# A change to a kernel

A Trainium2 kernel in raw Bass. Each change is traced through the code before it is run; then its result is given, and at the end why.

## The inputs

From the reference program:

~~~python
kernel_name = 'mk_decoder_postln_d2_seqx_r8_714a7e'
~~~

The reference program's inputs, by name, type and shape:

~~~text
x: float32 [8, 128, 256]
ctx_2048: float32 [8, 128, 256]
fside_S2_0: float32 [128]
L0_attn_w_qkv: float32 [256, 6144]
L0_attn_w_o: float32 [2048, 256]
L0_xattn_ssm_kernel: float32 [16, 256]
L0_xattn_D: float32 [16]
L0_ffn_gate: float32 [256, 32]
L0_ffn_gate_up_proj: float32 [32, 256, 192]
L0_ffn_down_proj: float32 [32, 96, 256]
L1_attn_wq: float32 [256, 256]
L1_attn_wk: float32 [64, 256]
L1_attn_wv: float32 [64, 256]
L1_attn_wo: float32 [256, 256]
L1_xattn_k: float32 [16, 256]
L1_ffn_Wg: float32 [704, 256]
L1_ffn_Wu: float32 [704, 256]
L1_ffn_Wd: float32 [256, 704]
L1_ffn_Wr: float32 [8, 256]
L1_ffn_Ag: float32 [8, 16, 256]
L1_ffn_Bg: float32 [8, 704, 16]
L1_ffn_Au: float32 [8, 16, 256]
L1_ffn_Bu: float32 [8, 704, 16]
L1_ffn_Ad: float32 [8, 16, 704]
L1_ffn_Bd: float32 [8, 256, 16]
~~~

## The kernel

This version passes the check below. Parts that the changes do not touch are left out, as marked.

~~~python
from contextlib import ExitStack
import concourse.bass as bass
from concourse import mybir
F32 = mybir.dt.float32
F32R = mybir.dt.float32r
BF16 = mybir.dt.bfloat16
U32 = mybir.dt.uint32
ALU = mybir.AluOpType
ACT = mybir.ActivationFunctionType
AX = mybir.AxisListType.X
P = 128
B, S, D = 8, 128, 256
DK = D // P
TOK = B * S
HALF = TOK // 2
# ... lines 16 to 18 left out
NE0, TOP0, INTER = 32, 4, 96
NB0 = NE0 * INTER // P
# ... lines 21 to 28 left out
A_WO = 3 * DK * P
C_DOWN = 2 * DK * P
F_BASE = 2 * DK * P
F_WD = F_BASE
F_AD = F_WD + D
# ... lines 34 to 38 left out
R_GATE, R_WR, R_AG, R_AU = 0, NE0, NE0 + NE1, NE0 + NE1 + P
R_COLS = R_AU + P
Q_W, Q_WS, K_W, K_WS, V_W, O_W = 0, D, 2 * D, 3 * D, 4 * D, 4 * D + NKV * HD
Q_COLS = O_W + D
# ... lines 43 to 45 left out
CONST_COLS = C_IOTA + NE0
GATE, UP = (2, 0), (3, 1)
def count(value):
    return max(value, 0) if isinstance(value, int) else value
# ... lines 50 to 56 stand in the diff
    with eng.Fori(1, n // 2 - 1) as i:
        body(2 * i, 0)
        body(2 * i + 1, 1)
    body(n - 2, 0)
    body(n - 1, 1)
def decoder_layers(nc, x_nat, x_t, ctx_t, w_attn0, wo_attn0, toep0, skip0, w_res, w_moe, w_down0, sel3, w_attn1, toep1, bias1,
                   w_ffn1, w_low, sel_low, w_bd, consts, out):
    with ExitStack() as ctx:
        def sb(name, shape, dt=F32):
            return ctx.enter_context(nc.sbuf_tensor(name, shape, dt))
        def sem(name):
            return ctx.enter_context(nc.semaphore(name))
        bank = ctx.enter_context(nc.psum_tensor("bank", [P, 8, 512], F32))
        xN = sb("xN", [P, B, D])
        rN = sb("rN", [P, B, D])
        xT = sb("xT", [P, DK, TOK])
        xTh = sb("xTh", [P, DK, TOK], F32R)
        xTl = sb("xTl", [P, DK, TOK], F32R)
# ... lines 75 to 78 left out
        bd = sb("bd", [P, D])
        ring = sb("ring", [P, 2, A_WO])
        outring = sb("outring", [P, 2, D])
# ... lines 82 to 106 left out
        with ExitStack() as last_stage:
# ... lines 108 to 116 left out
            wd1 = sb_last("wd1", [P, FB, D])
        with ExitStack() as first_stages:
# ... lines 119 to 121 left out
            HTh = sb_first("HTh", [P, 2, HALF])
            HTl = sb_first("HTl", [P, 2, HALF])
# ... lines 124 to 133 left out
        def take(cols, fresh=False):
            if fresh:
                cut[0] = 0
            a = arena[:, cut[0]:cut[0] + cols]
            cut[0] += cols
            assert cut[0] <= limit[0]
            return a
        QT = take(2 * TOK, True).rearrange("p (s t) -> p s t", s=2)
        KT = take(2 * TOK).rearrange("p (s t) -> p s t", s=2)
        VT = take(2 * TOK).rearrange("p (s t) -> p s t", s=2)
        VTc = take(TOK)
        E = take(TOK)
        outh = sb("outh", [P, 2, D], F32R)
        outl = sb("outl", [P, 2, D], F32R)
# ... lines 148 to 151 left out
        oT = take(2 * TOK, True).rearrange("p (l b s) -> p l b s", l=2, b=B)
        kv = take(4 * 512).rearrange("p (s m n) -> p s m n", s=2, m=2)
        prod = take(2 * 512).rearrange("p (s n) -> p s n", s=2)
        bx1 = take(2 * TOK).rearrange("p (l b s) -> p l b s", l=2, b=B)
        bx1v = take(2 * TOK).rearrange("p (l b s) -> p l b s", l=2, b=B)
        skr = take(2 * B * CH).rearrange("p (l n) -> p l n", l=2)
        toep = sb("toep", [P, 4, D])
        dskip = sb("dskip", [P, CH])
# ... lines 160 to 166 stand in the diff
        hit = take(B * NE0).rearrange("p (b e) -> p b e", b=B)
        rw = take(B * NE0).rearrange("p (b e) -> p b e", b=B)
        rwT = sb("rwT", [P, TOK], BF16)
        rw3 = sb("rw3", [P, B, 3, NE0], BF16)
        sel = sb("sel", [P, NB0 * P], BF16)
        selstage = take(NB0 * P)
        logitT = take(2 * S)
# ... lines 174 to 176 left out
        wqh, wql = (VTch, VTcl), (Eh, El)
        limit[0] = ARENA - 4 * TOK
        TC = take(4 * TOK, True).rearrange("p (w r b t) -> p w r b t", w=2, r=2, b=B)
        TS = take(4 * TOK).rearrange("p (w r b t) -> p w r b t", w=2, r=2, b=B)
        ke = take(4 * 512).rearrange("p (s q t) -> p s q t", s=4, q=REP)
        Pe = take(4 * 512).rearrange("p (s n) -> p s n", s=4)
# ... lines 183 to 215 left out
        vl_done = sem("vl_done")
        ones_done = sem("ones_done")
        wo_hi = sem("wo_hi")
# ... lines 219 to 224 stand in the diff
        ln_var = sem("ln_var")
        ln_sd = sem("ln_sd")
# ... lines 227 to 229 left out
        xt_high = sem("xt_high")
        xt_psum = sem("xt_psum")
        xt_act = sem("xt_act")
        xt_hl = sem("xt_hl")
# ... lines 234 to 251 left out
        rwt_done = sem("rwt_done")
        g_done = sem("g_done")
        u_done = sem("u_done")
        r_done = sem("r_done")
        silu_done = sem("silu_done")
        gu_done = sem("gu_done")
        h_done = sem("h_done")
        down_done = sem("down_done")
# ... lines 260 to 319 left out
        sp_settled = sem("sp_settled")
        ad_in = [sem("ad_in0"), sem("ad_in1")]
        ring_in = [sem("ring_in0"), sem("ring_in1")]
        toep_in = [sem("toep_in0"), sem("toep_in1"), sem("toep_in2"), sem("toep_in3")]
        lowraw_in = [sem("lowraw_in0"), sem("lowraw_in1")]
        outring_in = [sem("outring_in0"), sem("outring_in1")]
        block = ctx.enter_context(nc.Block())
        @block.sync
        def _(sp):
            sp.dma_start(xT[:], x_t.rearrange("(k p) t -> p k t", p=P)).then_inc(xt_in, 16)
            def load_attn0(h, slot):
                sp.wait_ge(w_split, count(h - 1))
                settle(sp, sp_settled)
                sp.dma_start(ring[:, slot, 0:A_WO], w_attn0[h, :, :]).then_inc(ring_in[slot], 16)
                sp.wait_ge(wo_split, count(h - 1))
                settle(sp, sp_settled)
                sp.dma_start(outring[:, slot, :], wo_attn0[h, :, :]).then_inc(outring_in[slot], 16)
# ... lines 337 to 350 left out
            with sp.Fori(1, NH // 2) as i:
                load_attn0(2 * i, 0)
                load_attn0(2 * i + 1, 1)
            def load_toep(src, layer, h, slot):
                sp.wait_ge(conv_done, count(2 * (CH * layer + h - 3)))
# ... lines 356 to 368 stand in the diff
                    sp.wait_ge(adp_done, f - 1)
                sp.dma_start(ring[:, slot, 0:F_BASE], w_ffn1[f, :, 0:F_BASE]).then_inc(ring_in[slot], 16)
                sp.dma_start(ring[:, slot, F_BASE:F_RING], w_ffn1[f, :, F_AD:F_AD + P]).then_inc(ad_in[slot], 16)
            def load_low(f, slot):
                if f == 2:
                    sp.wait_ge(low_split, 4)
                elif f > 2:
                    sp.wait_ge(stack_lo, 2 * (f - 2))
# ... lines 377 to 384 stand in the diff
            sp.wait_ge(ot_psum, 4)
# ... lines 386 to 394 stand in the diff
            load_low(0, 0)
            with sp.Fori(1, CH // 4) as i:
# ... lines 397 to 402 left out
            sp.dma_start(wd1[:], w_ffn1[:, :, F_WD:F_WD + D].rearrange("f p d -> p f d")).then_inc(wd_in, 16)
# ... lines 404 to 406 left out
            for j, done in ((1, ln_x0), (0, ln_x1)):
                sp.wait_ge(done, 6 * B // 2)
                half = slice(j * B // 2, (j + 1) * B // 2)
# ... lines 410 to 412 left out
        def _(pool):
            def split_attn0(h, slot):
                pool.wait_ge(ring_in[slot], 8 * (h - slot) + 16)
                pool.wait_ge(proj_done, count(6 * (h - 1)))
                settle(pool, pool_settled)
                if isinstance(h, int) and h == 0:
                    pool.wait_ge(hi_first, 1)
                else:
                    pool.tensor_copy(ringh[:, slot, :], ring[:, slot, 0:A_WO]).then_inc(hi_done, 1)
                    pool.wait_ge(hi_done, h)
                pool.tensor_tensor(ringl[:, slot, :], ring[:, slot, 0:A_WO], ringh[:, slot, :].bitcast(F32),
                                   ALU.subtract).then_inc(w_split, 1)
            split_attn0(0, 0)
            split_attn0(1, 1)
            with pool.Fori(1, NH // 2) as i:
                split_attn0(2 * i, 0)
                split_attn0(2 * i + 1, 1)
            def split_moe(n, slot):
                pool.wait_ge(ring_in[slot], 8 * (NH + n - slot) + 16)
# ... lines 432 to 435 left out
                settle(pool, pool_settled)
                pool.tensor_copy(ringh[:, slot, 0:C_DOWN], ring[:, slot, 0:C_DOWN]).then_inc(hi_done, 1)
                pool.wait_ge(hi_done, NH + n)
                pool.tensor_tensor(ringl[:, slot, 0:C_DOWN], ring[:, slot, 0:C_DOWN],
                                   ringh[:, slot, 0:C_DOWN].bitcast(F32), ALU.subtract).then_inc(w_split, 1)
            def conv_products(layer, h, slot, left, right):
                pool.wait_ge(conv_done, count(2 * (CH * layer + h - 1)))
                for m in range(DK):
# ... lines 444 to 446 left out
                    pool.tensor_tensor(o, a, c, ALU.mult).then_inc(kv_done, 1)
# ... lines 448 to 464 left out
            for k in range(DK):
                ins = pool.tensor_copy(wqh[k][:], wq1[:, k, 0:4 * D])
            ins.then_inc(wq_hi, 1)
            pool.wait_ge(wq_hi, 1)
            for k in range(DK):
                pool.tensor_tensor(wql[k][:], wq1[:, k, 0:4 * D], wqh[k][:].bitcast(F32), ALU.subtract)\
                    .then_inc(wq_split, 1)
            pool.wait_ge(sel_in, 16)
            pool.tensor_copy(sel[0:3 * NE0, :], selstage[0:3 * NE0, :]).then_inc(const_conv, 1)
            pool.tensor_copy(causalb[:], cst[:, C_CAUSAL:C_CAUSAL + P]).then_inc(const_conv, 1)
            pool.tensor_copy(identb[:], ident).then_inc(const_conv, 1)
# ... lines 476 to 481 stand in the diff
            ins.then_inc(ag_hi, 1)
            pool.wait_ge(ag_hi, 1)
            for k in range(DK):
                ins = pool.tensor_tensor(agl[:, k, :], wres[:, k, R_AG:R_AG + 2 * P], agh[:, k, :].bitcast(F32),
                                         ALU.subtract)
            ins.then_inc(wres_split, 1)
            hq = cst[:, C_HQ:C_HQ + REP].unsqueeze(2).broadcast_to([P, REP, S])
            def rotate(w, r, j):
                n = 4 * j + 2 * w + r
                pool.wait_ge(rope_done, 2 * n + 2)
                b = slice(4 * j, 4 * j + 4)
                pool.tensor_tensor(TC[:, w, r, b, :], TC[:, w, r, b, :], TS[:, w, r, b, :], ALU.add)\
                    .then_inc(rot_done, 1)
            def spread(b, r):
# ... lines 496 to 499 left out
                pool.tensor_tensor(ke[:, n % 4, :, :], TC[:, 1, r, b, :].unsqueeze(1).broadcast_to([P, REP, S]), hq,
                                   ALU.mult).then_inc(ke_done, 1)
# ... lines 502 to 517 left out
            for m in range(DK):
                ins = pool.tensor_tensor(bx1[:, m, :, :], cT[:, m, :, :], bb, ALU.mult)
# ... lines 520 to 539 left out
            def split_ffn1(f, slot):
                pool.wait_ge(ring_in[slot], 8 * (NH + NB0 + f - slot) + 16)
                if f >= 2:
                    pool.wait_ge(up1_done, 2 * VAR * (f - 2) + 2)
                pool.tensor_copy(ringh[:, slot, 0:F_BASE], ring[:, slot, 0:F_BASE]).then_inc(hi_done, 1)
                pool.wait_ge(hi_done, NH + NB0 + f)
                pool.tensor_tensor(ringl[:, slot, 0:F_BASE], ring[:, slot, 0:F_BASE],
                                   ringh[:, slot, 0:F_BASE].bitcast(F32), ALU.subtract).then_inc(w_split, 1)
# ... lines 548 to 557 left out
            def stack_weights(f, slot):
# ... lines 559 to 564 left out
                for q in range(2):
                    pool.wait_ge(stack_hi, 2 * f)
                    low = bstk[P // 2:P, slot, q * NE1 * P:(q + 1) * NE1 * P]
                    pool.tensor_tensor(low, lowraw[P // 2:P, slot, q * NE1 * P:(q + 1) * NE1 * P], low.bitcast(F32),
                                       ALU.subtract).then_inc(stack_lo, 1)
# ... lines 570 to 576 left out
        def _(act):
            act.wait_ge(ring_in[0], 16)
            act.activation(ringh[:, 0, :], ring[:, 0, 0:A_WO], ACT.Copy).then_inc(hi_first, 1)
# ... lines 580 to 596 left out
            def high_e(h, j):
                act.wait_ge(en_done, 2 * h + j + 1)
                act.wait_ge(csum_done, count(2 * (h - 1) + j + 1))
                half = slice(j * HALF, (j + 1) * HALF)
                act.activation(Eh[:, half], E[:, half], ACT.Copy).then_inc(eh_done, 1)
            def high_v(h, j):
                act.wait_ge(vc_done, 2 * h + j + 1)
                act.wait_ge(out0_done, h)
                half = slice(j * HALF, (j + 1) * HALF)
                act.activation(VTch[:, half], VTc[:, half], ACT.Copy).then_inc(vh_done, 1)
            def high_out(n, slot, used, at):
                act.wait_ge(outring_in[slot], 8 * (n - slot) + 16)
                act.wait_ge(used, at)
                act.activation(outh[:, slot, :], outring[:, slot, :], ACT.Copy).then_inc(wo_hi, 1)
# ... lines 611 to 626 left out
            for j in range(2):
                evac_q(0, 0, j)
# ... lines 629 to 642 stand in the diff
                    act.activation(xN[:, b, :], rN[:, b, :], ACT.Identity, bias=shift[:, i:i + 1],
                                   scale=rstd[:, b:b + 1]).then_inc(ln_x0, 1)
                deviations(1 - lead)
                if not turn:
                    return
                for n, (k, j) in enumerate(((0, 0), (1, 0), (0, 1), (1, 1))):
                    act.wait_ge(xt_psum, 4 * layer_norm + n + 1)
                    act.activation(xT[:, k, j * HALF:(j + 1) * HALF], bank[:, 2 * k + j, :], ACT.Copy)\
                        .then_inc(xt_act, 1)
                    if high:
                        act.activation(xTh[:, k, j * HALF:(j + 1) * HALF], bank[:, 2 * k + j, :], ACT.Copy)\
                            .then_inc(xt_high, 1)
# ... lines 655 to 662 left out
            norm_and_turn(0)
            for h in range(4, CH):
                skip_diagonal(h)
            norm_and_turn(1, high=True)
            def silu(i):
                act.wait_ge(g_done, i + 1)
                if i >= 2:
                    act.wait_ge(gu_done, i - 1)
                act.activation(SG[:, i % 2, :], bank[:, 3 * (i % 2), :], ACT.Silu).then_inc(silu_done, 1)
            def high_half(i):
                act.wait_ge(h_done, i + 1)
                if i >= 2:
                    act.wait_ge(down_done, i - 1)
                act.activation(HTh[:, i % 2, :], HT[:, i % 2, :], ACT.Copy).then_inc(hh_done, 1)
            def high_down(n):
                if n < 2:
                    high_out(NH + n, n % 2, out0_banks, 4)
                else:
                    high_out(NH + n, n % 2, down_done, 2 * (n - 1))
            silu(0)
            act.wait_ge(lt_psum, 1)
# ... lines 684 to 709 stand in the diff
                    act.wait_ge(weighed, t // 4 - 1)
                act.activation(PT[:, t % 8, :], bank[:, 6 + t % 2, :], ACT.Copy).then_inc(turned_out, 1)
# ... lines 712 to 731 left out
            norm_and_turn(3)
            norm_and_turn(4, high=True)
# ... lines 734 to 758 left out
        def _(dve):
# ... lines 760 to 785 left out
            def recip(h, j):
# ... lines 787 to 790 left out
                dve.tensor_tensor(e, e, rinv[:, 4 * j:4 * j + 4].unsqueeze(2).broadcast_to([P, 4, S]), ALU.mult)\
                    .then_inc(en_done, 1)
            def low_e(h, j):
                dve.wait_ge(eh_done, 2 * h + j + 1)
                half = slice(j * HALF, (j + 1) * HALF)
                dve.tensor_tensor(El[:, half], E[:, half], Eh[:, half].bitcast(F32), ALU.subtract)\
                    .then_inc(el_done, 1)
            def low_v(h, j):
                dve.wait_ge(vh_done, 2 * h + j + 1)
                half = slice(j * HALF, (j + 1) * HALF)
                dve.tensor_tensor(VTcl[:, half], VTc[:, half], VTch[:, half].bitcast(F32), ALU.subtract)\
                    .then_inc(vl_done, 1)
            def low_out(n, slot):
                dve.wait_ge(wo_hi, n + 1)
                dve.tensor_tensor(outl[:, slot, :], outring[:, slot, :], outh[:, slot, :].bitcast(F32), ALU.subtract)\
                    .then_inc(wo_split, 1)
            def scale_v(h, slot, j):
# ... lines 808 to 810 left out
                dve.tensor_tensor(VTc[:, j * HALF:(j + 1) * HALF], bank[:, 2 + j, :],
                                  VT[:, slot, j * HALF:(j + 1) * HALF], ALU.mult).then_inc(vc_done, 1)
# ... lines 813 to 827 left out
                scale_v(h, slot, 1)
                low_v(h, 1)
# ... lines 830 to 839 stand in the diff
                    dve.wait_ge(ln_x0, 4 * layer_norm)
                def add(q):
                    dve.wait_ge(produced, steps[q])
                    return dve.tensor_tensor(rN[:, 2 * q:2 * q + 2, :],
                                             bank[:, first_bank + q, :].rearrange("p (b d) -> p b d", b=2),
                                             xN[:, 2 * q:2 * q + 2, :], ALU.add)
# ... lines 846 to 853 stand in the diff
                    link(ins)
                    half = slice(4 * j, 4 * j + 4)
                    dve.tensor_scalar(ve[:, half], mv[:, half, 1], EPS, None, ALU.add).then_inc(ln_var, 1)
                    if j == lead:
                        link(dve.tensor_scalar(nmean[:], mv[:, half, 0], -1.0, None, ALU.mult))
                def deviation_inverse(j):
                    half = slice(4 * j, 4 * j + 4)
                    dve.wait_ge(ln_sd, 2 * layer_norm + (j != lead) + 1)
                    link(dve.reciprocal(rstd[:, half], sd[:, half]))
# ... lines 863 to 877 stand in the diff
                deviation_inverse(1 - lead)
# ... lines 879 to 885 stand in the diff
                    half = slice(j * HALF, (j + 1) * HALF)
                    dve.tensor_tensor(xTl[:, k, half], xT[:, k, half], xTh[:, k, half].bitcast(F32), ALU.subtract)\
                        .then_inc(xt_hl, 1)
            norm(0, out0_banks, [1, 2, 3, 4])
            def conv_reduce(layer, h, slot, gate):
                for l in range(DK):
# ... lines 892 to 895 left out
                    dve.tensor_tensor(prod[:, l, :].rearrange("p (b j i) -> p b j i", b=B, j=CI),
                                      bank[:, 2 * slot + l, :].rearrange("p (b j i) -> p b j i", b=B, j=CI),
                                      g, ALU.mult).then_inc(prod_done, 1)
# ... lines 899 to 909 left out
            norm(1, ot_psum, [1, 2, 3, 4])
            for j in range(2):
                split_x(0, j)
            def chosen(values, n, top, mask, scratch, between=None):
                for b in range(B):
# ... lines 915 to 929 stand in the diff
                        link(dve.tensor_tensor(mask, mask, scratch, ALU.add))
            dve.wait_ge(logit_done, 1)
            lg = bank[:, 4, 0:B * NE0].rearrange("p (b e) -> p b e", b=B)
            link(dve.tensor_reduce(m1[:], lg, AX, ALU.max))
            dve.tensor_tensor(e0, lg, m1[:].unsqueeze(2).broadcast_to([P, B, NE0]), ALU.subtract)\
                .then_inc(logits_shifted, 1)
# ... lines 936 to 951 stand in the diff
            gated(0)
            dve.wait_ge(logits_exp, 1)
            chosen(e0, NE0, TOP0, hit, rest, gated)
            link(dve.tensor_tensor(rw, hit, e0, ALU.mult))
            link(dve.tensor_reduce(s1[:], rw, AX, ALU.add))
            link(dve.reciprocal(r1[:], s1[:]))
            link(dve.tensor_tensor(rw, rw, r1[:].unsqueeze(2).broadcast_to([P, B, NE0]), ALU.mult))
            link(dve.tensor_copy(rw3[:, :, 0, :], rw))
# ... lines 960 to 993 stand in the diff
            for j in range(2):
                for w in range(2):
                    for r in range(2):
                        if (j, w, r) == (0, 1, 0):
                            split_x(1, 1)
                        for t, (dst, table) in enumerate(((TC, cos), (TS, sin))):
                            n = 8 * j + 4 * w + 2 * r + t
                            dve.wait_ge(qkv_psum, n + 1)
                            dve.tensor_tensor(dst[:, w, r, 4 * j:4 * j + 4, :],
                                              bank[:, QKV_BANKS[n % 4], :].rearrange("p (b t) -> p b t", b=4),
                                              table, ALU.mult).then_inc(rope_done, 1)
# ... lines 1005 to 1008 left out
            def norm_y(n):
# ... lines 1010 to 1014 left out
                dve.tensor_tensor(to, y[:, :, :, 0:HD], yr[:].unsqueeze(3).broadcast_to([P, REP, NKV // 2, HD]), ALU.mult)\
                    .then_inc(yn_done, 1)
            for t in range(B * NKV):
# ... lines 1018 to 1023 left out
                dve.tensor_tensor(Pe[:, t % 4, :].rearrange("p (q s) -> p q s", q=REP), sc,
                                  mx1[:, t % 4, :].unsqueeze(2).broadcast_to([P, REP, S]), ALU.subtract)\
# ... lines 1026 to 1031 left out
            norm(3, wo_done, [1, 2, 3, 4])
# ... lines 1033 to 1068 left out
            def low_input(n):
                dve.wait_ge(a_hi, n + 1)
                dve.tensor_tensor(ahl[:, n % 2, 1, :], bank[:, n, :], ahl[:, n % 2, 0, :].bitcast(F32),
                                  ALU.subtract).then_inc(a_lo, 1)
# ... lines 1073 to 1101 left out
            def gated(f, e, c):
                k = 2 * (VAR * f + e) + c
                if e == 0:
                    if c == 0:
                        h = later[f]
                    else:
                        if f >= 2:
                            dve.wait_ge(f_wd, f - 1)
                        h = HB[:, f % 2, :]
                else:
                    n = NE1 * f + e - 1
                    if n >= 6:
                        dve.wait_ge(f_adp, 2 * ((n - 6) // EH) + c + 1)
                    h = HF[:, c, n % 6, :]
                dve.wait_ge(f_silu, k + 1)
                dve.wait_ge(up1_done, k + 1)
                dve.tensor_tensor(h, bank[:, UP[c], :], SF[:, c, :], ALU.mult).then_inc(f_mul, 1)
# ... lines 1119 to 1124 left out
            for c in range(2):
                dve.wait_ge(wt_evac, c + 1)
                dve.tensor_tensor(HB[:, c, :], bank[:, 6 + c, :], SF[:, c, :], ALU.mult).then_inc(dw_done, 1)
            norm(5, bd_done, [3, 4, 1, 2], first_bank=2, lead=1)
        @block.tensor
        def _(pe):
            halves = [slice(0, HALF), slice(HALF, TOK)]
# ... lines 1132 to 1160 left out
            def out_products(o, xh, xl, wh, wl, first, final):
                pe.matmul(o, xh, wh, start=first, stop=False, skip_group_check=True)
                pe.matmul(o, xl, wh, start=False, stop=False, skip_group_check=True)
                return pe.matmul(o, xh, wl, start=False, stop=final, skip_group_check=True)
# ... lines 1165 to 1200 left out
            def turn(layer_norm, batches=range(B)):
                for b in batches:
                    pe.wait_ge(ln_x1 if b >= 4 else ln_x0, 4 * layer_norm + b % 4 + 1)
# ... lines 1204 to 1226 left out
            def turn_back():
                for b in range(B):
                    for l in range(DK):
                        ins = pe.transpose(bank[:, 4 + b // 2, (b % 2) * D + l * P:(b % 2) * D + (l + 1) * P],
# ... lines 1231 to 1233 left out
            def conv_layer(layer):
                for h in range(4):
                    conv(layer, h, h)
                with pe.Fori(1, CH // 4) as i:
# ... lines 1238 to 1243 left out
            turn(1)
            pe.wait_ge(wres_in, 16)
            def logits():
                pe.wait_ge(xt_act, 8)
                for k in range(DK):
                    for g in range(4):
                        ins = pe.matmul(bank[32 * g:32 * (g + 1), 6, 0:2 * S], wres[:, k, R_GATE:R_GATE + NE0],
                                        xT[:, k, 2 * g * S:2 * (g + 1) * S], start=(k == 0), stop=(k == DK - 1))
                ins.then_inc(lt_psum, 1)
            def turn_logits():
                pe.wait_ge(lt_evac, 1)
                to = bank[:, 4, 0:B * NE0].rearrange("p (g i e) -> p i g e", g=4, i=2)
# ... lines 1256 to 1258 left out
            def turn_router():
                pe.wait_ge(rw3_done, 1)
                pe.wait_ge(const_conv, 3)
                rwt = bank[0:3 * NE0, 5, :].bitcast(BF16)
                for b in range(B):
# ... lines 1264 to 1272 stand in the diff
                else:
# ... lines 1274 to 1334 stand in the diff
            pe.wait_ge(wq1_in, 16)
            for j in range(2):
                for w in range(2):
                    for r in range(2):
                        if (j, w, r) == (0, 1, 0):
                            turn(2, range(B // 2, B))
                        for t in range(2):
# ... lines 1342 to 1358 stand in the diff
                for k in range(DK):
                    ins = pe.matmul(bank[:, 6, b * NKV * HD:(b + 1) * NKV * HD], xT[:, k, b * S:(b + 1) * S],
# ... lines 1361 to 1365 left out
            def scores1(n):
# ... lines 1367 to 1376 left out
                for t in (2 * n, 2 * n + 1):
                    rows = slice(32 * (t % 4), 32 * (t % 4) + 32)
# ... lines 1379 to 1434 left out
            for n in range(4):
                pe.wait_ge(xt_hl, 10 + 2 * (n % 2))
# ... lines 1437 to 1465 left out
            pe.wait_ge(xt_hl, 12)
# ... lines 1467 to 1499 left out
            def between(f, slot, e):
                if e in (1, 2) and f > 0:
                    down_ranks(f - 1, 1 - slot, 1, e - 1)
                if e == 3:
                    pe.wait_ge(wd_in, 16)
                    pe.wait_ge(f_mul, 2 * VAR * f + 2)
                if e in (3, 4, 7, 8):
                    b = {3: 4, 4: 5, 7: 6, 8: 7}[e]
                    ins = down_base(f, b, HB[:, f % 2, :])
                    if b == 7:
                        ins.then_inc(f_wd, 1)
                if e in (5, 6):
                    down_ranks(f, slot, 0, e - 5)
            def ffn1(f, slot):
                for e in range(VAR):
                    for c in range(2):
# ... lines 1516 to 1523 left out
                        elif f < FB - 1:
                            if c == 0:
                                pe.wait_ge(w_split, NH + NB0 + f + 2)
# ... lines 1527 to 1529 left out
            pe.wait_ge(w_split, NH + NB0 + 1)
# ... lines 1531 to 1552 left out
def kernel(**inputs):
# ... lines 1554 to 1566 left out
    w_moe = gu.transpose(3, 2, 0, 1, 4).reshape(NB0, P, C_DOWN)
# ... lines 1568 to 1626 left out
~~~

## The check

Each version is built for the chip and then run in the instruction-level simulator with its race detector on. The run must end, and the outputs must be finite and agree with the reference within bounds. A version can fail by a data race, a semaphore race, a deadlock, NaN or inf, wrong values, a read of memory that it has not written, or a refusal by the build. The simulator fills memory that was never written with NaN and refuses most reads of bytes that still belong to an earlier tile.

## Change 1, to the kernel above

~~~diff
--- before.py
+++ after.py
@@ -50,7 +50,11 @@
 def settle(eng, sem):
     eng.sem_inc(sem, 1)
 QKV_BANKS = (4, 5, 0, 2)
-EXPERT_ORDER = list(range(2 * NB0 - 4)) + [2 * NB0 - 4, 2 * NB0 - 2, 2 * NB0 - 3, 2 * NB0 - 1]
+LAG = 6
+NP0 = 2 * NB0
+DOWN_ORDER = list(range(NP0 - 4)) + [NP0 - 4, NP0 - 2, NP0 - 3, NP0 - 1]
+POOL_LOWS = DOWN_ORDER[NP0 - 4:]
+ROUTE_BANKS = {NP0 - 5: 0, NP0 - 4: 3, NP0 - 3: 2, NP0 - 2: 0, NP0 - 1: 3}
 def two_at_a_time(eng, n, body):
     body(0, 0)
     body(1, 1)
@@ -160,7 +164,7 @@
         diag = sb("diag", [P, 4, P])
         bias_bc = sb("bias_bc", [P, S])
         SG = take(2 * 512, True).rearrange("p (s n) -> p s n", s=2)
-        H1 = take(4 * 512).rearrange("p (s n) -> p s n", s=4)
+        H1 = take(LAG * 512).rearrange("p (s n) -> p s n", s=LAG)
         HT = take(2 * 512).rearrange("p (s n) -> p s n", s=2)
         e0 = take(B * NE0).rearrange("p (b e) -> p b e", b=B)
         rest = take(B * NE0).rearrange("p (b e) -> p b e", b=B)
@@ -219,6 +223,7 @@
         wo_split = sem("wo_split")
         hh_done = sem("hh_done")
         hl_done = sem("hl_done")
+        hl_pool = sem("hl_pool")
         out0_done = sem("out0_done")
         out0_banks = sem("out0_banks")
         sum_done = sem("sum_done")
@@ -356,13 +361,12 @@
                 settle(sp, sp_settled)
                 flat = src[h, :, :]
                 sp.dma_start(toep[:, slot, :], flat).then_inc(toep_in[slot], 16)
-            def load_moe(n, slot):
+            def load_moe(n):
                 sp.wait_ge(w_split, NH + n - 1)
-                settle(sp, sp_settled)
-                sp.dma_start(ring[:, slot, 0:C_DOWN], w_moe[n, :, :]).then_inc(ring_in[slot], 16)
+                sp.dma_start(ring[:, n % 2, 0:C_DOWN], w_moe[n, :, :]).then_inc(ring_in[n % 2], 16)
+            def load_down(n):
                 sp.wait_ge(wo_split, NH + n - 1)
-                settle(sp, sp_settled)
-                sp.dma_start(outring[:, slot, :], w_down0[n, :, :]).then_inc(outring_in[slot], 16)
+                sp.dma_start(outring[:, n % 2, :], w_down0[n, :, :]).then_inc(outring_in[n % 2], 16)
             def load_ffn1(f, slot):
                 sp.wait_ge(w_split, NH + NB0 + f - 1)
                 if f >= 2:
@@ -377,8 +381,9 @@
                 sp.dma_start(lowraw[:, slot, :], w_low[f, :, :]).then_inc(lowraw_in[slot], 16)
             for h in range(4):
                 load_toep(toep0, 0, h, h)
-            load_moe(0, 0)
-            load_moe(1, 1)
+            for n in range(2):
+                load_moe(n)
+                load_down(n)
             with sp.Fori(1, CH // 4) as i:
                 for slot in range(4):
                     load_toep(toep0, 0, 4 * i + slot, slot)
@@ -386,9 +391,11 @@
             sp.dma_start(selstage[0:3 * NE0, :], sel3).then_inc(sel_in, 16)
             for h in range(4):
                 load_toep(toep1, 1, h, h)
-            with sp.Fori(1, NB0 // 2) as i:
-                load_moe(2 * i, 0)
-                load_moe(2 * i + 1, 1)
+            for n in range(2, NB0 + 3):
+                if n < NB0:
+                    load_moe(n)
+                if n >= 5:
+                    load_down(n - 3)
             load_ffn1(0, 0)
             load_ffn1(1, 1)
             sp.dma_start(lowraw[:, 1, :], sel_low).then_inc(sel_low_in, 16)
@@ -476,6 +483,10 @@
             with pool.Fori(1, NB0 // 2) as i:
                 split_moe(2 * i, 0)
                 split_moe(2 * i + 1, 1)
+            for k in range(NP0 - 4, NP0):
+                pool.wait_ge(hh_done, k + 1)
+                pool.tensor_tensor(HTl[:, k % 2, :], HT[:, k % 2, :], HTh[:, k % 2, :].bitcast(F32), ALU.subtract)\
+                    .then_inc(hl_pool, 1)
             pool.wait_ge(wres_in, 16)
             for k in range(DK):
                 ins = pool.tensor_copy(agh[:, k, :], wres[:, k, R_AG:R_AG + 2 * P])
@@ -629,14 +640,12 @@
             for j in range(2):
                 evac_v(0, 0, j)
             two_at_a_time(act, NH, head)
-            def norm_and_turn(layer_norm, turn=True, high=False, lead=0, between=None):
+            def norm_and_turn(layer_norm, turn=True, high=False, lead=0):
                 def deviations(j):
                     half = slice(j * B // 2, (j + 1) * B // 2)
                     act.wait_ge(ln_var, 2 * layer_norm + (j != lead) + 1)
                     act.activation(sd[:, half], ve[:, half], ACT.Sqrt).then_inc(ln_sd, 1)
                 deviations(lead)
-                if between:
-                    between()
                 act.wait_ge(ln_scale, layer_norm + 1)
                 for i in range(B // 2):
                     b = lead * B // 2 + i
@@ -684,26 +693,20 @@
             act.activation(logitT, bank[:, 6, 0:2 * S], ACT.Copy).then_inc(lt_evac, 1)
             act.wait_ge(logits_shifted, 1)
             act.activation(e0, e0, ACT.Exp).then_inc(logits_exp, 1)
-            for i in range(1, 2 * NB0 - 4):
+            for i in range(1, NP0):
                 silu(i)
-                if i >= 3:
-                    high_half(i - 3)
-                if i % 2 == 0:
-                    high_down(i // 2 - 1)
-            silu(44)
-            high_half(41)
-            high_down(21)
+                if i >= LAG:
+                    high_half(i - LAG)
+                if i % 2 == 1 and i >= 5:
+                    high_down((i - 5) // 2)
             high_half(42)
-            silu(45)
+            high_down(22)
             high_half(43)
             high_half(44)
-            high_down(22)
-            silu(46)
-            high_half(45)
             high_down(23)
-            high_half(46)
-            silu(47)
-            norm_and_turn(2, high=True, between=lambda: high_half(47))
+            for k in range(45, NP0):
+                high_half(k)
+            norm_and_turn(2, high=True)
             def evac_pt(t):
                 act.wait_ge(turned, t + 1)
                 if t >= 8:
@@ -830,10 +833,7 @@
             evac_k(0, 0, 0)
             evac_k(0, 0, 1)
             two_at_a_time(dve, NH, head)
-            def norm(layer_norm, produced, steps, first_bank=4, lead=0, between=(None,) * 4):
-                def other(n):
-                    if between[n]:
-                        between[n]()
+            def norm(layer_norm, produced, steps, first_bank=4, lead=0, apart=False):
                 if layer_norm == 0:
                     dve.wait_ge(x_in, 16)
                 if layer_norm > 0:
@@ -846,8 +846,6 @@
                 def statistics(j):
                     for b in range(4 * j, 4 * j + 4):
                         ins = dve.bn_stats(st[:, b, :], rN[:, b, :])
-                    if j == lead:
-                        other(0)
                     link(ins)
                     for b in range(4 * j, 4 * j + 4):
                         ins = dve.bn_aggr(mv[:, b, :], st[:, b, :])
@@ -863,15 +861,12 @@
                 add(2 * lead)
                 link(add(2 * lead + 1))
                 statistics(lead)
-                if between[1]:
-                    other(1)
-                else:
+                if not apart:
                     add(2 - 2 * lead)
                     link(add(3 - 2 * lead))
                 deviation_inverse(lead)
                 dve.tensor_tensor(shift[:], nmean[:], rstd[:, 4 * lead:4 * lead + 4], ALU.mult).then_inc(ln_scale, 1)
-                if between[1]:
-                    other(2)
+                if apart:
                     add(2 - 2 * lead)
                     link(add(3 - 2 * lead))
                 statistics(1 - lead)
@@ -879,7 +874,6 @@
                 for b in range(4 - 4 * lead, B - 4 * lead):
                     dve.tensor_scalar(xN[:, b, :], rN[:, b, :], mv[:, b, 0:1], rstd[:, b:b + 1],
                                       ALU.subtract, ALU.mult).then_inc(ln_x1, 1)
-                other(3)
             def split_x(n_split, j):
                 for k in range(DK):
                     dve.wait_ge(xt_high, 4 * n_split + 2 * j + k + 1)
@@ -915,15 +909,17 @@
                     ins = dve.max(top8[:, b, :], values[:, b, :])
                 link(ins)
                 for b in range(B):
-                    if b == B // 2 and between:
-                        between(1)
                     ins = dve.max_index(idx8[:, b, :], top8[:, b, :], values[:, b, :])
+                if between:
+                    between(1)
                 link(ins)
                 link(dve.tensor_copy(idxf[:], idx8[:]))
                 iota = cst[:, C_IOTA:C_IOTA + n].unsqueeze(1).broadcast_to([P, B, n])
                 for r in range(top):
-                    if r == 2 and between:
+                    if r == 1 and between:
                         between(2)
+                    if r == 3 and between:
+                        between(3)
                     at = idxf[:, :, r:r + 1].broadcast_to([P, B, n])
                     link(dve.tensor_tensor(scratch if r else mask, iota, at, ALU.is_equal))
                     if r:
@@ -936,16 +932,22 @@
             def gated(i):
                 dve.wait_ge(silu_done, i + 1)
                 dve.wait_ge(u_done, i + 1)
-                dve.tensor_tensor(H1[:, i % 4, :], bank[:, 1, :], SG[:, i % 2, :], ALU.mult).then_inc(gu_done, 1)
-            def routed(i):
-                dve.wait_ge(r_done, i + 1)
-                dve.wait_ge(gu_done, i + 1)
-                if i >= 2:
-                    dve.wait_ge(hl_done, i - 1)
-                dve.tensor_tensor(HT[:, i % 2, :], bank[:, 2, :], H1[:, i % 4, :], ALU.mult).then_inc(h_done, 1)
-            def low_half(i):
-                dve.wait_ge(hh_done, i + 1)
-                dve.tensor_tensor(HTl[:, i % 2, :], HT[:, i % 2, :], HTh[:, i % 2, :].bitcast(F32), ALU.subtract)\
+                if i >= LAG:
+                    dve.wait_ge(h_done, i - LAG + 1)
+                dve.tensor_tensor(H1[:, i % LAG, :], bank[:, 1, :], SG[:, i % 2, :], ALU.mult).then_inc(gu_done, 1)
+            def routed(k):
+                p = DOWN_ORDER[k]
+                dve.wait_ge(r_done, k + 1)
+                dve.wait_ge(gu_done, p + 1)
+                if k - 2 >= NP0 - 4:
+                    dve.wait_ge(hl_pool, k - 2 - (NP0 - 4) + 1)
+                elif k >= 2:
+                    dve.wait_ge(hl_done, k - 1)
+                dve.tensor_tensor(HT[:, k % 2, :], bank[:, ROUTE_BANKS.get(k, 2), :], H1[:, p % LAG, :], ALU.mult)\
+                    .then_inc(h_done, 1)
+            def low_half(k):
+                dve.wait_ge(hh_done, k + 1)
+                dve.tensor_tensor(HTl[:, k % 2, :], HT[:, k % 2, :], HTh[:, k % 2, :].bitcast(F32), ALU.subtract)\
                     .then_inc(hl_done, 1)
             def low_down(n):
                 low_out(NH + n, n % 2)
@@ -960,34 +962,29 @@
             link(dve.tensor_tensor(rest, rw, rw3[:, :, 0, :], ALU.subtract))
             link(dve.tensor_copy(rw3[:, :, 1, :], rest))
             dve.tensor_tensor(rw3[:, :, 2, :], rest, rw3[:, :, 1, :], ALU.subtract).then_inc(rw3_done, 1)
+            gated(4)
             dve.wait_ge(rwt_psum, 1)
             dve.tensor_copy(rwT[0:3 * NE0, :], bank[0:3 * NE0, 5, :].bitcast(BF16)).then_inc(rwt_done, 1)
-            for i in range(3, 2 * NB0 - 4):
+            gated(5)
+            for i in range(LAG, NP0):
+                routed(i - LAG)
                 gated(i)
-                routed(i - 3)
-                low_half(i - 3)
-                if i % 2 == 1:
-                    low_down((i - 3) // 2)
-            gated(44)
-            routed(41)
-            low_half(41)
+                low_half(i - LAG)
+                if i % 2 == 0:
+                    low_down((i - 6) // 2)
+            low_down(21)
             routed(42)
+            routed(43)
             low_half(42)
-            low_down(21)
-            gated(45)
-            routed(43)
+            low_down(22)
             low_half(43)
             routed(44)
-            low_half(44)
-            low_down(22)
             routed(45)
-            gated(46)
-            low_half(45)
             low_down(23)
             routed(46)
-            low_half(46)
-            norm(2, down_done, [2 * NB0 - 2] * 2 + [2 * NB0] * 2,
-                 between=(lambda: gated(47), lambda: routed(47), lambda: low_half(47), lambda: split_x(1, 0)))
+            routed(47)
+            norm(2, down_done, [NP0 - 2] * 2 + [NP0] * 2, apart=True)
+            split_x(1, 0)
             dve.wait_ge(wq1_in, 16)
             cos = cst[:, C_COS:C_COS + P].unsqueeze(1).broadcast_to([P, 4, S])
             sin = cst[:, C_SIN:C_SIN + P].unsqueeze(1).broadcast_to([P, 4, S])
@@ -1264,9 +1261,8 @@
                     ins = pe.transpose(rwt[:, b * S:(b + 1) * S], rw3[:, b, :, :].rearrange("p c e -> p (c e)"),
                                        identb[:])
                 ins.then_inc(rwt_psum, 1)
-                pe.wait_ge(rwt_done, 1)
             def gates(i):
-                n, j = EXPERT_ORDER[i] // 2, EXPERT_ORDER[i] % 2
+                n, j = i // 2, i % 2
                 pe.wait_ge(w_split, NH + n + 1)
                 if i < 2:
                     pe.wait_ge(xt_hl, 2 + 2 * i)
@@ -1274,61 +1270,61 @@
                     pe.wait_ge(silu_done, i - 1)
                 split_product(bank[:, 3 * (i % 2), :], n % 2, 0, j).then_inc(g_done, 1)
             def ups(i):
-                n, j = EXPERT_ORDER[i] // 2, EXPERT_ORDER[i] % 2
+                n, j = i // 2, i % 2
                 if i == 0:
                     pe.wait_ge(xt_hl, 4)
                 else:
                     pe.wait_ge(gu_done, i)
                 split_product(bank[:, 1, :], n % 2, DK * P, j).then_inc(u_done, 1)
-            def routes(i):
-                n, j = EXPERT_ORDER[i] // 2, EXPERT_ORDER[i] % 2
-                if i >= 1:
-                    pe.wait_ge(h_done, i)
-                pe.matmul(bank[:, 2, :], sel[0:3 * NE0, n * P:(n + 1) * P], rwT[0:3 * NE0, halves[j]],
+            def routes(k):
+                n, j = DOWN_ORDER[k] // 2, DOWN_ORDER[k] % 2
+                if k in ROUTE_BANKS and k < NP0 - 3:
+                    pe.wait_ge(silu_done, k + 4)
+                elif k in ROUTE_BANKS:
+                    pe.wait_ge(h_done, k - 2)
+                elif k >= 1:
+                    pe.wait_ge(h_done, k)
+                pe.matmul(bank[:, ROUTE_BANKS.get(k, 2), :], sel[0:3 * NE0, n * P:(n + 1) * P], rwT[0:3 * NE0, halves[j]],
                           start=True, stop=True).then_inc(r_done, 1)
-            def downs(i):
-                n, j = EXPERT_ORDER[i] // 2, EXPERT_ORDER[i] % 2
+            def downs(k):
+                n, j = DOWN_ORDER[k] // 2, DOWN_ORDER[k] % 2
                 pe.wait_ge(wo_split, NH + n + 1)
-                pe.wait_ge(hl_done, i + 1)
+                if k >= NP0 - 4:
+                    pe.wait_ge(hl_pool, k - (NP0 - 4) + 1)
+                else:
+                    pe.wait_ge(hl_done, k + 1)
                 for b in range(4 * j, 4 * j + 4):
                     t = slice((b % 4) * S, (b % 4 + 1) * S)
-                    ins = out_products(bank[:, 4 + b // 2, (b % 2) * D:(b % 2 + 1) * D], HTh[:, i % 2, t], HTl[:, i % 2, t],
+                    ins = out_products(bank[:, 4 + b // 2, (b % 2) * D:(b % 2 + 1) * D], HTh[:, k % 2, t], HTl[:, k % 2, t],
                                        outh[:, n % 2, :], outl[:, n % 2, :], n == 0 and b % 2 == 0, n == NB0 - 1)
                 ins.then_inc(down_done, 1)
             gates(0)
             logits()
             ups(0)
             turn_logits()
-            for i in range(1, 2 * NB0 - 4):
+            for i in range(1, LAG):
                 gates(i)
                 ups(i)
-                if i == 3:
-                    turn_router()
-                if i >= 3:
-                    routes(i - 3)
-                if i >= 4:
-                    downs(i - 4)
-            gates(44)
-            ups(44)
-            routes(41)
-            downs(40)
+            turn_router()
+            for i in range(LAG, NP0):
+                gates(i)
+                if i == LAG:
+                    pe.wait_ge(rwt_done, 1)
+                routes(i - LAG)
+                ups(i)
+                if i > LAG:
+                    downs(i - LAG - 1)
             routes(42)
-            gates(45)
-            ups(45)
+            downs(41)
             routes(43)
-            downs(41)
             routes(44)
             downs(42)
-            gates(46)
             routes(45)
             downs(43)
-            ups(46)
+            routes(46)
             downs(44)
-            routes(46)
+            routes(47)
             downs(45)
-            gates(47)
-            ups(47)
-            routes(47)
             downs(46)
             downs(47)
             turn(2, range(B // 2))
@@ -1342,17 +1338,19 @@
                             n = 8 * j + 4 * w + 2 * r + t
                             if n >= 4:
                                 pe.wait_ge(rope_done, n - 3)
-                            pe.wait_ge(xt_hl, 6 + 2 * j)
                             if n == 2:
                                 pe.wait_ge(xt_act, 10)
                             col = ((Q_W, Q_WS), (K_W, K_WS))[w][t]
+                            o = bank[:, QKV_BANKS[n % 4], :]
+                            c = slice(col + r * P, col + (r + 1) * P)
                             for k in range(DK):
                                 pe.wait_ge(wq_split, k + 1)
-                                c = slice(col + r * P, col + (r + 1) * P)
-                                o = bank[:, QKV_BANKS[n % 4], :]
+                                pe.wait_ge(xt_high, 5 + 2 * j + k)
                                 pe.matmul(o, wqh[k][:, c], xTh[:, k, halves[j]], start=(k == 0), stop=False)
-                                pe.matmul(o, wqh[k][:, c], xTl[:, k, halves[j]], start=False, stop=False)
-                                ins = pe.matmul(o, wql[k][:, c], xTh[:, k, halves[j]], start=False, stop=(k == DK - 1))
+                                pe.matmul(o, wql[k][:, c], xTh[:, k, halves[j]], start=False, stop=False)
+                            for k in range(DK):
+                                pe.wait_ge(xt_hl, 5 + 2 * j + k)
+                                ins = pe.matmul(o, wqh[k][:, c], xTl[:, k, halves[j]], start=False, stop=(k == DK - 1))
                             ins.then_inc(qkv_psum, 1)
             pe.wait_ge(xt_act, 12)
             for b in range(B):
~~~

### Trace

1. Hunks in order.
   - `LAG = 6`, `DOWN_ORDER`, `ROUTE_BANKS` replace `EXPERT_ORDER`; `POOL_LOWS` is new.
   - `H1` grows from 4 to 6 slots of 512 in the arena, and later takes shift by 1024 columns.
   - Semaphore `hl_pool` is new.
   - SP: `load_moe` is split from `load_down`, unrolled, without `settle`.
   - Pool: four low halves (k = 44..47) write `HTl`.
   - ACT and DVE: `silu`, `high_half`, `high_down`, `gated`, `routed`, `low_half`, `low_down` are reordered; `norm` takes `apart`; `chosen` places `between` differently.
   - PE: gates and ups run in plain order; routes use banks 2, 0, 3; downs lag by 7; Q/K products take the low input last.

2. Space. The MoE takes are SG 0-1024, H1 1024-4096, HT 4096-5120, e0/rest/hit/rw 5120-6144, selstage (24*128 = 3072) 6144-9216, logitT 9216-9472. The next phase takes 4096+4096+2048+2048 = 12288 under `ARENA - 4 * TOK`, so 9472 columns lie well below that. Does the moved selstage DMA hit live data? It covers part of bx1 (5120-7168) and all of bx1v (7168-9216). The DMA waits `ot_psum` 4, the turn-back of the finished convolution. logitT lands where skr began, but is written after norm 1. No live reader is printed.

3. SP. `load_moe(n)` waits `w_split` NH+n-1, so split n-2 has read the slot. `load_down(n)` waits `wo_split` NH+n-1, so `low_out` of n-2 has read it, and `high_out` before that through `wo_hi`. One DMA per slot semaphore is outstanding at each reuse. The loop n = 2..26 issues loads 2..23 and downs 2..23. Without `settle`, the waits are constants, as in `load_ffn1`. Could SP block? `load_down(n)` needs `low_down(n-2)`, at DVE i = 2n+2, and holds back `load_moe(n+4)`, first needed by gates(2n+8). There is slack.

4. Start. DVE does gated(0), then gated(1), (2), (3) inside `chosen`; with top = 4, r reaches 3. gated(4) follows `rw3_done`, then the wait on `rwt_psum`. PE ups(5) waits `gu_done` 5, met by gated(4), then `turn_router` runs. No cycle. `between(1)` sits before `link(ins)`, but `ins` is still the last `max_index`, so the increment stays with its producer. Bank 5 is rewritten by downs(0) only after PE waited `rwt_done` at i = 6.

5. Middle trip, i = 20. PE: gates(20), routes(14) waiting `h_done` 14, ups(20), downs(13). DVE: routed(14), gated(20) waiting `h_done` 15, low_half(14), low_down(7). gated(20) writes H1 slot 2, last read by routed(14): the wait covers it. ACT: silu(20), high_half(14) waiting `down_done` 13, that is downs(12), the last reader of that HTh slot. high_down(7) at ACT i = 19 waits `down_done` 12, downs(11), issued at PE i = 18. downs(14) at PE i = 21 needs `wo_split` of tile 7, produced at DVE i = 20. Progress holds.

6. Tail counts. The DVE loop ends with routed(41), low_half(41), low_down(20); 21, 22, 23 follow once each. ACT ends with high_half(41), high_down(21), then 42, 22, 43, 44, 23, 45..47. `hl_done` reaches 44, `hl_pool` 4. routed(45) waits `hl_done` 44; routed(46) waits `hl_pool` 1, the Pool read of HT for k = 44; routed(47) waits 2. HT reuse is ordered.

7. Does Pool overwrite `HTl` under PE? Pool k = 44 waits `hh_done` 45; high_half(44) waited `down_done` 43, so downs(42) has finished with slot 0. k = 45 to 47 repeat this with 44, 45, 46. PE reads after `hl_pool` 1..4. Operands are in SBUF, legal for GpSimd, and the subtraction matches `ringl`'s form.

8. Route banks. routes(43) to bank 0 waits `silu_done` 47: silu(46) was bank 0's last reader. routes(44) to bank 3 waits 48: silu(47). routes(45), bank 2, waits `h_done` 43: routed(42). routes(46), bank 0, waits 44: routed(43). routes(47), bank 3, waits 45: routed(44). All readers are covered; each product starts its own bank, as the Trainium skill's PSUM page requires with `first_mm`.

9. Is the tail circular? routes(42) needs `h_done` 42; downs(41) needs `hl_done` 42; high_down(22) needs `down_done` 42. routed(42), routed(43), low_half(42), low_down(22), low_half(43) follow. downs(42) needs `hl_done` 43 and tile 21; high_half(44) then has `down_done` 43. downs(43) gives 44 to high_down(23). downs(44) needs `hl_pool` 1 and tile 22; routes(47) has `h_done` 45; downs(45) needs tile 23 and `hl_pool` 2. high_half(46) and (47) get `down_done` 45 and 46. Every wait has an earlier source.

10. `DOWN_ORDER` ends 44, 46, 45, 47: half 0 of tiles 22 and 23, then half 1. `down_done` 46 therefore completes banks 4 and 5, and 48 completes 6 and 7, matching norm's steps. H1 slot `p % LAG` follows p: 42..47 occupy six distinct slots. With `apart`, the second adds wait 48 after `ln_scale`; ACT sends `ln_sd` after high_half(47), which needs `h_done` 48, from routed(47), and `down_done` 46.

11. Q/K. Norm 2 raises `xt_high` to 5, 6 for half 0 and 7, 8 for half 1; `5 + 2 * j + k` fits, as does `xt_hl`. Does the lost early `xt_hl` wait expose a bank? Bank 4/5 adds precede `ln_x0`. Bank 0 at n = 2: its second ACT read is xTh(0,0), count 5. Bank 2 at n = 3: count 6, already waited at n = 0, k = 1. At j = 1 `turn` has run before n = 4, and `split_x(1, 1)` supplies 7 and 8. Start and stop flags stay first and last.

12. Arena reuse after MoE: DVE writes TS from column 4096, over HT, after `qkv_psum`; PE issued those products after waiting `hl_pool` 4, so Pool's reads are done.

13. Left out are split_moe's own waits and any hidden use of `EXPERT_ORDER`; the printed lines show no fault there. The riskiest new access is Pool's `HTl` write, closed by `pool.wait_ge(hh_done, k + 1)` behind ACT's `down_done` wait. Forecast: the version should pass.

Verdict before the run: it passes the check (chance of passing: 86 in 100).

### Result

The version passed the check. It also gave the right result on a Trainium2 chip.

## Why change 1 passed

A near version deadlocked:

~~~text
DeadlockException: Deadlock detected!
simulate(): machine quiescent with 18 timeline(s) still parked — deadlock:
  Core 0: PE waits for DVE, DVE waits for PE.
  The program has branches, so an instruction said to be still to come may never run.
  Core 0: PE is stuck at I-5512 (Matmult, kernel.py:1128): gu_done (Sem168) is 4 and must be >= 5. DVE I-2933 (TensorTensor, kernel.py:933) would add 1, but comes 2 instructions after I-2930, where DVE is stuck; 43 more instructions would add to it.
[cut]
~~~

From that version to this one (the hunks that bear on the fault; 4 others are left out):

~~~diff
--- before.py
+++ after.py
@@ -959,7 +963,7 @@
             link(dve.tensor_copy(rw3[:, :, 1, :], rest))
             dve.tensor_tensor(rw3[:, :, 2, :], rest, rw3[:, :, 1, :], ALU.subtract).then_inc(rw3_done, 1)
+            gated(4)
             dve.wait_ge(rwt_psum, 1)
             dve.tensor_copy(rwT[0:3 * NE0, :], bank[0:3 * NE0, 5, :].bitcast(BF16)).then_inc(rwt_done, 1)
-            gated(4)
             gated(5)
             for i in range(LAG, NP0):
~~~

The place where the near version broke is the start of the expert pipeline. With `LAG = 6`, PE runs `gates(i)` and `ups(i)` for i = 1 to 5 and only then `turn_router()`, which raises `rwt_psum`. `ups(5)` executes `pe.wait_ge(gu_done, i)`, so it needs five gated products before PE can reach the router transpose. DVE issues `gated(0)`, then `gated(1)`, `gated(2)` and `gated(3)` inside `chosen`, which gives 4. The line that keeps it right is `gated(4)` ahead of `dve.wait_ge(rwt_psum, 1)`.

The near version had `gated(4)` after that wait and the copy into `rwT`. PE then waited for `gu_done` 5 while DVE waited for `rwt_psum`, which PE raises only after `ups(5)`. The message reports `gu_done` at 4, needing 5, with the next increment 2 instructions past DVE's stop at I-2930. The part of the message shown names no semaphore for DVE, but it says that DVE waits for PE, and by the code that stop is the `rwt_psum` wait: the waits of `gated(4)` itself, `silu_done` 5 and `u_done` 5, can be met once PE is at `ups(5)`. The further 43 increments match `gated(5)` to `gated(47)`.

The rule comes from the code: a product that PE needs before `turn_router()` must precede DVE's wait on that transpose. Before the change, `turn_router()` came at i = 3, after `ups(3)`, which needed only `gu_done` 3.

The trace in hindsight. Step 4 decided the case: it puts `gated(4)` before the wait on `rwt_psum`, meets `ups(5)` at `gu_done` 5 and so rules out the cycle that the near version ran into. Steps 5, 6 and 9 recount correctly: `hl_done` ends at 44, `hl_pool` at 4, and each tail wait has an earlier source. The pass settles, for the simulator, the doubt in step 13 about the hidden waits of `split_moe` and a hidden use of `EXPERT_ORDER`; the chip run separately gave the right result. Step 2 rested partly on left-out lines, for the arena limit and the readers of the earlier buffers.

To carry over. When a software pipeline's lag is deepened, count how many products the consumer engine demands before the instruction that raises a semaphore, and check that the producer issues that many before it waits on that semaphore.
